# Two-layer graph neural network with mean and gated-maximum neighbour aggregation

A Trainium2 kernel in raw Bass, and a series of changes to it. Each change is traced through the code, then its result is given.

The kernel holds node features in `x_nodes`, with `T` consecutive nodes per partition, and a padded copy of the edge sources in `src_pad`. The sync queue loads these with plain transfers, and the Pool queue performs the indirect gathers and scatters that find each node's edges, reorder nodes by degree and fetch neighbour rows. The vector engine computes indices, layer norms and maxima, the scalar engine evicts and activates, and the tensor engine forms the products and sums. Everything is ordered by hand-counted semaphores: each transfer adds 16 to its semaphore, and the vector queue numbers many of its own steps on `s_dve` through `Steps`. There `done` only counts an instruction, while `link` counts it and then waits until every step so far has completed.

## The inputs

The reference program's inputs, by name, type and shape:

~~~text
x: float32 [12500, 64]
src: int32 [412500]
dst: int32 [412500]
L0_gnn_W_self: float32 [64, 64]
L0_gnn_W_neigh: float32 [64, 64]
L0_gnn_b: float32 [64]
L1_gnn_We1: float32 [128, 128]
L1_gnn_be1: float32 [128]
L1_gnn_We2: float32 [128, 1]
L1_gnn_be2: float32 [1]
L1_gnn_Wn1: float32 [192, 128]
L1_gnn_bn1: float32 [128]
L1_gnn_Wn2: float32 [128, 64]
L1_gnn_bn2: float32 [64]
~~~

## The kernel

This version passes the check below. Parts that the changes do not touch are left out, as marked.

~~~python
from contextlib import ExitStack
import concourse.bass as bass
from concourse import mybir
F32 = mybir.dt.float32
BF16 = mybir.dt.bfloat16
I32 = mybir.dt.int32
ALU = mybir.AluOpType
ACT = mybir.ActivationFunctionType
AX = mybir.AxisListType
P = 128
EPS = 1e-5
SLOTS = 4
STAGES = 2
STAGE_COLS = 16
GROUP_COLS = STAGES * STAGE_COLS
PLACES = GROUP_COLS // SLOTS
STAGE_CHUNKS = STAGE_COLS // SLOTS
RUN = 64
BINS = 64
PARTS = 5
PCOLS = 2
REC = 4
PIECES = 3
PAIRS = P // 2
SUBS = 4
SUB_PAIRS = PAIRS // SUBS
BANK_PAIRS = 4
PAIR_GROUPS = PAIRS // BANK_PAIRS
BANK = 512
FAR = 128.0
XSEMS = 16
class Steps:
    def __init__(self, eng, sem, alone):
        self.eng, self.sem, self.alone, self.base, self.n = eng, sem, alone, 0, 0
    def done(self, ins):
        ins.then_inc(self.sem, 1)
        self.n += 1
    def wait(self):
        self.eng.wait_ge(self.sem, self.base + self.n)
    def link(self, ins):
        self.done(ins)
        self.wait()
    def link_alone(self, ins):
        self.done(ins)
        self.alone(self.eng, self.sem, self.base + self.n)
    def at(self, base):
        self.base, self.n = base, 0
    def now(self):
        return self.base + self.n
def gnn_kernel(nc, x, src, dst, w_self, w_neigh, b0, we1, be1, we2, be2, wn1, bn1, wn2, bn2, out):
    N, D = x.shape
    E = src.shape[0]
    H = we1.shape[1]
    T = -(-N // P)
    NP = T * P
    ZROW = NP
    NROWS = NP + 1
    FULL = N // T
    REST = N - FULL * T
    ROW = max(r for r in range(1, T * D // (PARTS * PCOLS) + 1) if E % r == 0)
    TOP = E // ROW
    PASS = PARTS * PCOLS
    SITER = -(-(T + 1) // PASS)
    SCOLS = SITER * PASS
    THALF = 7
    TITER = T // (2 * THALF)
    FIRST = 4 * THALF
    assert TITER * 2 * THALF == T and T <= P and THALF * (SLOTS + 1) >= GROUP_COLS
    SRC_ROWS = -(-(E + RUN) // RUN)
    SRC_PAD = SRC_ROWS * RUN - E
    MAXCOLS = E + T * (SLOTS + 1)
    MAXCHUNKS = MAXCOLS // SLOTS + T
    MAXBLOCKS = E // RUN + T + 1
    STREAM = (MAXCOLS // RUN + 3 + THALF) * RUN
    def dram(name, shape, dt):
        return nc.dram_tensor(name, shape, dt).ap()
# ... lines 77 to 80 left out
    WORDS = 2 * D + REC
    records = dram("records", (NP, WORDS), F32)
    stream = dram("stream", (P, STREAM), I32)
    WROW = D + H
    OWN = H + 2 * D
    own_rows = dram("own_rows", (P, T * OWN), F32)
    hA_table = dram("hA_table", (NROWS, WROW), F32)
    with ExitStack() as ctx:
        def sb(name, shape, dt=F32):
            return ctx.enter_context(nc.sbuf_tensor(name, shape, dt))
        def psum(name, shape):
            return ctx.enter_context(nc.psum_tensor(name, shape, F32))
        def sem(name):
            return ctx.enter_context(nc.semaphore(name))
# ... lines 95 to 123 left out
        HOT_LO, HOT_HI = 2 * SUB_PAIRS * P, 2 * SUB_PAIRS * 2 * T
# ... lines 125 to 127 left out
        counts = counts_f[:, :].bitcast(BF16).rearrange("p (a n t) -> p a n t", a=2, n=P)
        x_nodes = counts_f[:, 0:T * D].rearrange("p (t d) -> p t d", d=D)
        h_nodes = counts_f[:, T * D:2 * T * D].rearrange("p (t d) -> p t d", d=D)
        ring = counts_f[:, 0:(GROUP_COLS + SLOTS - 1) * WROW]
# ... lines 132 to 149 left out
        sstage = sb("sstage", [P, PARTS, PCOLS], I32)
        cols = sb("cols", [P, T])
        cols2 = sb("cols2", [P, T])
        cols3 = sb("cols3", [P, T])
        icols = sb("icols", [P, T], I32)
        icols2 = sb("icols2", [P, T], I32)
        top_deg = sb("top_deg", [P, 1])
        tile_i = sb("tile_i", [P, 1], I32)
        tile_rank = sb("tile_rank", [P, 1])
        classes = sb("classes", [P, 1])
        over = sb("over", [1, 1])
        bins = sb("bins", [P, T])
        bin_before = sb("bin_before", [P, BINS])
        iota_bin = sb("iota_bin", [P, BINS])
        iota_run = sb("iota_run", [P, RUN])
        iota_i = sb("iota_i", [P, RUN], I32)
        q_i = sb("q_i", [P, SCOLS], I32)
        bin_tot = sb("bin_tot", [P, BINS])
# ... lines 168 to 232 left out
        s_w = sem("s_w")
        s_x = sem("s_x")
        s_tab = sem("s_tab")
        s_dve = sem("s_dve")
        s_q = sem("s_q")
# ... lines 238 to 301 left out
        s_ownw = [sem(f"s_ownw{c}") for c in range(2)]
        s_hAw = [sem(f"s_hAw{c}") for c in range(2)]
        s_own = sem("s_own")
        s_finished = sem("s_finished")
        s_pre = sem("s_pre")
        s_act = sem("s_act")
        s_mirror = sem("s_mirror")
        s_cmax = sem("s_cmax")
        s_acc = sem("s_acc")
        s_z = sem("s_z")
        s_gate = sem("s_gate")
        s_msg = sem("s_msg")
        s_msgf = sem("s_msgf")
        s_hid = sem("s_hid")
        s_hids = sem("s_hids")
        s_outs = sem("s_outs")
        s_outw = [sem(f"s_outw{h}") for h in range(2)]
        def tile_word(eng, i, at, low, high):
            return eng.value_load(ctl[0:1, bass.ds(i, 1), at:at + 1].rearrange("p a b -> p (a b)"),
                                  min_val=low, max_val=high)
        def tile_slots(eng, i):
            return tile_word(eng, i, 0, SLOTS + 1, MAXCOLS), tile_word(eng, i, 1, 0, MAXCOLS)
        def tile_chunks(eng, i):
            return tile_word(eng, i, 5, 2, MAXCHUNKS), tile_word(eng, i, 6, 0, MAXCHUNKS)
        def tile_blocks(eng, i):
            return tile_word(eng, i, 2, 1, MAXBLOCKS), tile_word(eng, i, 3, 0, MAXBLOCKS)
        def tile_more(eng, i):
            return tile_word(eng, i, 8, 1, MAXBLOCKS), tile_word(eng, i, 9, 0, MAXBLOCKS)
        def groups(eng):
            return eng.value_load(tot[0:1, 1:2], min_val=1, max_val=MAXCOLS // GROUP_COLS + 1)
        def highest_degree(eng):
            return eng.value_load(tot[0:1, 2:3], min_val=0, max_val=E)
        def at_tile(t, i, lo=0, hi=None):
            hi = t.shape[2] if hi is None else hi
            return t[:, bass.ds(i, 1), lo:hi].rearrange("p a b -> p (a b)")
        def wait_alone(eng, s, value):
            eng.wait_ge(s, value)
            eng.sem_inc(s_passed, 1)
        TAB_DMAS = 16 * 3
        X_DMAS = 16 * (3 if REST else 2)
        W_DMAS = 16 * 14
        H0_DMAS = 16 * (1 + 2 * TITER)
        block = ctx.enter_context(nc.Block())
        @block.gpsimd
        def _(pool):
            pool.iota(q_i[:, :], pattern=[[1, SCOLS]], base=0, channel_multiplier=T).then_inc(s_const, 1)
            pool.iota(iota_i[:, :], pattern=[[1, RUN]], base=0, channel_multiplier=0).then_inc(s_const, 1)
            pool.iota(tile_i[:, :], pattern=[[0, 1]], base=1, channel_multiplier=P).then_inc(s_const, 1)
            pool.iota(iota_p[:, :], pattern=[[1, P]], base=0, channel_multiplier=0).then_inc(s_const, 1)
            pool.wait_ge(s_zero, 1)
            pool.affine_select(out=ident[:, :], in_=ones[:, :], compare_op=ALU.is_equal, fill=0.0, base=0,
                               pattern=[[-1, P]], channel_multiplier=1).then_inc(s_const, 1)
            pool.iota(merge_max[:, :], pattern=[[0, T // THALF], [RUN, THALF]], base=0,
                      channel_multiplier=0).then_inc(s_const, 1)
            pool.affine_select(out=upper[:, :], in_=ones[:, :], compare_op=ALU.is_gt, fill=0.0, base=0,
                               pattern=[[1, P]], channel_multiplier=-1).then_inc(s_const, 1)
            def gather(to, table, idx, axis=0):
                return pool.indirect_dma_start(to, None, table, bass.IndirectOffsetOnAxis(ap=idx, axis=axis))
            with pool.Fori(0, SITER) as it:
                for a in range(PARTS):
                    wait_alone(pool, s_idx, it * PARTS + a + 1)
                    for k in range(PCOLS):
                        gather(got[:, a, k, :], dst_rows, sstage[:, a, k:k + 1]).then_inc(s_got[a], 16)
            with pool.Fori(0, TITER) as it:
                for h in range(2):
                    wait_alone(pool, s_rec, 6 * it + 3 * h + 3)
                    for k in range(THALF):
                        pool.indirect_dma_start(
                            records[:, :], bass.IndirectOffsetOnAxis(
                                ap=rank_rec[:, h, k, WORDS:WORDS + 1].bitcast(I32), axis=0),
                            rank_rec[:, h, k, 0:WORDS], None).then_inc(s_recw[h], 16)
            pool.wait_ge(s_tab, TAB_DMAS)
            with pool.Fori(0, TITER) as it:
                for h in range(2):
                    wait_alone(pool, s_tidx, 2 * it + h + 1)
                    for k in range(THALF):
                        gather(runs[:, h, k, :], src_pad[:, :], tstage[:, h, k, 1:2], axis=1).then_inc(s_land[h], 16)
            pool.wait_ge(s_ctl, 4)
# ... lines 380 to 392 left out
                            for s in range(SLOTS):
                                col = (c * SLOTS + s) % STAGE_COLS
                                gather(places[:, c * SLOTS + s, :], table[:, :],
                                       stage[:, h, col:col + 1]).then_inc(ly.got[c], 16)
            pool.wait_ge(s_h0w, H0_DMAS)
            with pool.If(highest_degree(pool) > RUN):
                with pool.Fori(0, T) as i:
                    n, before = tile_more(pool, i)
                    with pool.Fori(0, n) as b:
                        wait_alone(pool, s_xidx, before + b + 2)
                        for k in range(RUN):
                            gather(ring0[:, k, :], h0_table[:, :], xidx[:, k:k + 1]).then_inc(s_xgot[k % XSEMS], 16)
            with pool.Fori(0, T // 2) as j:
                for c in range(2):
                    wait_alone(pool, s_abs, j * 4 + (2 * c + 2))
                    pool.indirect_dma_start(
                        hA_table[:, :], bass.IndirectOffsetOnAxis(ap=node_id[:, c, 0:1], axis=0),
                        node[:, c, H + D:H + D + WROW], None).then_inc(s_hAw[c], 16)
            for c in range(2):
                pool.wait_ge(s_hAw[c], 16 * (T // 2))
            gather_layer(l1, hA_table, ring1, s_row, 16)
            with pool.Fori(0, TITER) as it:
                for h in range(2):
                    wait_alone(pool, s_outs, 4 * it + 2 * h + 2)
                    for k in range(THALF):
                        pool.indirect_dma_start(
                            out[:, :], bass.IndirectOffsetOnAxis(ap=out_idx[:, h, k, 0:1], axis=0),
                            out_rows[:, h, k, :], None, bounds_check=N - 1,
                            oob_is_err=False).then_inc(s_outw[h], 16)
            for h in range(2):
                pool.wait_ge(s_outw[h], 16 * THALF * TITER)
        @block.sync
        def _(sp):
            with nc.allow_non_contiguous_dma(reason="every ROW-th entry of the sorted list"):
                sp.dma_start(dst_top[:], dst_rows[:, 0:1].rearrange("a b -> (a b)")).then_inc(s_topd, 16)
            sp.wait_ge(s_topd, 16)
            sp.dma_start(top_i[:, :], dst_top[:].unsqueeze(0).to_broadcast([P, TOP])).then_inc(s_top, 16)
            sp.wait_ge(s_zero, 2)
            by = FULL // 16 * 16
            sp.dma_start(x_nodes[0:by], x[0:by * T, :].rearrange("(p t) d -> p t d", p=by)).then_inc(s_x, 16)
            sp.dma_start(x_nodes[by:FULL], x[by * T:FULL * T, :].rearrange("(p t) d -> p t d", p=FULL - by)).then_inc(s_x, 16)
            if REST:
                sp.dma_start(x_nodes[FULL:FULL + 1, 0:REST], x[FULL * T:N, :].unsqueeze(0)).then_inc(s_x, 16)
            flat_src = src_pad.rearrange("a b -> (a b)")
            even = E // P * P
            sp.dma_start(flat_src[0:even].rearrange("(a b) -> a b", a=P),
                         src[0:even].rearrange("(a b) -> a b", a=P)).then_inc(s_tab, 16)
            sp.dma_start(flat_src[even:E].unsqueeze(0), src[even:E].unsqueeze(0)).then_inc(s_tab, 16)
            sp.dma_start(flat_src[E:E + SRC_PAD].unsqueeze(0), src_tail[0:1, :]).then_inc(s_tab, 16)
            for h in range(2):
                sp.wait_ge(s_recw[h], 16 * THALF * TITER)
            ranks = records.rearrange("(p t) w -> p t w", p=P)
            sp.dma_start(ranked_f[:, 0:FIRST, :], ranks[:, 0:FIRST, 2 * D:WORDS]).then_inc(s_rank[0], 16)
            sp.wait_ge(s_rank[0], 16)
            sp.dma_start(ranked_f[:, FIRST:T, :], ranks[:, FIRST:T, 2 * D:WORDS]).then_inc(s_rank[1], 16)
            sp.wait_ge(s_ctl, 4)
            sp.sem_inc(s_rfree, 2)
            def write_tiles(it, h):
                _, before = tile_slots(sp, it * (2 * THALF) + h * THALF)
                wait_alone(sp, s_mask, it * (2 * THALF) + (h + 1) * THALF)
                sp.dma_start(stream[:, bass.ds(before, THALF * RUN)], runs_m[:, h, :]).then_inc(s_wr, 16)
                wait_alone(sp, s_wr, it * 32 + 16 * (h + 1))
                sp.sem_inc(s_rfree, 1)
            with sp.Fori(0, TITER - 1) as it:
                for h in range(2):
                    write_tiles(it, h)
            for h in range(2):
                write_tiles(TITER - 1, h)
            with sp.If(highest_degree(sp) > RUN):
                with sp.Fori(0, T) as i:
                    n, before = tile_blocks(sp, i)
                    _, slots_before = tile_slots(sp, i)
                    with sp.Fori(0, n) as b:
                        wait_alone(sp, s_blkm, before + b + 1)
                        col = nc.s_assert_within(slots_before + b * RUN, 0, STREAM - RUN,
                                                 skip_runtime_bounds_check_because="a tile's blocks start before its end")
                        sp.dma_start(stream[:, bass.ds(col, RUN)], runs_m[:, 0, 0:RUN]).then_inc(s_blkw, 16)
                        wait_alone(sp, s_blkw, (before + b + 1) * 16)
            slots = sp.value_load(tot[0:1, 0:1], min_val=T, max_val=MAXCOLS)
            sp.dma_start(stream[:, bass.ds(slots, RUN)], zcols[:, :]).then_inc(s_wr, 16)
            sp.wait_ge(s_wr, 16 * (T // THALF + 1))
            def relay_layer(ly, mirror):
                n = groups(sp)
                with sp.Fori(0, n) as g:
                    for h in range(STAGES):
                        for c in range(STAGE_CHUNKS * h, STAGE_CHUNKS * (h + 1)):
# ... lines 479 to 497 left out
            def load_edges(t, c):
                _, before = tile_slots(sp, t)
                sp.dma_start(win[:, c, :], stream[:, bass.ds(before, RUN)]).then_inc(s_win[c], 16)
            def load_nodes(t, c):
                sp.dma_start(xh[:, c, :], records_by_tile[:, bass.ds(t, 1), 0:2 * D].rearrange("p a w -> p (a w)")
                             ).then_inc(s_xh[c], 16)
# ... lines 504 to 517 left out
                    load_nodes(q * 2 + (c - 2), c)
            for c in range(2):
                sp.wait_ge(s_x1, T + c - 3)
                load_nodes(T - 2 + c, c)
            for h in range(STAGES):
                sp.dma_start(stage[:, h, :], stream[:, h * STAGE_COLS:(h + 1) * STAGE_COLS]).then_inc(l1.staged[h], 16)
            relay_layer(l1, True)
        @block.vector
        def _(v):
            st = Steps(v, s_dve, wait_alone)
            def bc(t, n):
                return t.unsqueeze(2).to_broadcast([t.shape[0], t.shape[1], n])
            def bc_mid(t, n):
                return t.unsqueeze(1).to_broadcast([t.shape[0], n, t.shape[1]])
            v.memset(ones[:, :], 1.0).then_inc(s_zero, 1)
            st.done(v.memset(zeros[:, :], 0.0))
            st.done(v.memset(one1[:, :], 1.0))
            st.done(v.memset(src_tail[:, :], 0))
            st.done(v.memset(runs_m[:, :, :], ZROW))
            st.done(v.memset(zcols[:, :], ZROW))
            st.done(v.memset(eps_col[:, :], EPS))
            st.done(v.memset(rec[:, :, :], 0))
            st.done(v.memset(iota_hi2[:, :, :, :], -1.0))
            st.done(v.memset(hT[D:D + 1, :], 1.0))
            st.link(v.memset(x_nodes[96:P], 0.0))
            v.memset(stats[:, :], 0.0).then_inc(s_zero, 1)
            v.wait_ge(s_const, 7)
            st.link(v.tensor_copy(q_node[:, :], q_i[:, :]))
            v.tensor_scalar(q_mid[:, :], q_node[:, :], -0.5, None, ALU.add).then_inc(s_q, 1)
            v.wait_ge(s_top, 16)
            v.tensor_copy(top[:, :], top_i[:, :]).then_inc(s_q, 1)
            st.done(v.tensor_copy(iota_bin[:, :], iota_i[:, 0:BINS]))
            st.done(v.tensor_copy(ident_b[:, :], ident[:, :]))
            st.done(v.tensor_copy(iota_lo2[:, :, :], bc(iota_p[:, :], 2)))
            for h in range(2):
                half = slice(h * (P // 2), (h + 1) * (P // 2))
                st.done(v.tensor_copy(iota_hi2[half, h, :, :], bc(iota_p[half, 0:T], 2)))
            st.done(v.tensor_copy(iota_run[:, :], iota_i[:, :]))
            st.done(v.tensor_copy(tile_rank[:, :], tile_i[:, :]))
            def rows_of(at, after):
                v.wait_ge(s_bal, after)
                st.link(v.tensor_scalar(row[:, at], balance[:, at], 0.5, TOP / 2 - 1, ALU.mult, ALU.add))
                st.link_alone(v.tensor_scalar(row[:, at], row[:, at], 0.0, None, ALU.max))
            def stage_rows(at, a):
                v.tensor_copy(sstage[:, a, :], row[:, at]).then_inc(s_idx, 1)
            def count(it, a):
                v.wait_ge(s_got[a], 16 * PCOLS * (it + 1))
                for k in range(PCOLS):
                    col = bass.ds(it * PASS + a * PCOLS + k, 1)
                    ins = v.tensor_scalar(below_out[:, k, :], got[:, a, k, :], q_node[:, col], 0.0, ALU.is_lt, ALU.add,
                                          accum_out=below[:, col])
                st.link_alone(ins)
            for a in range(PARTS):
                rows_of(slice(a * PCOLS, (a + 1) * PCOLS), (a + 1) * PCOLS)
                stage_rows(slice(a * PCOLS, (a + 1) * PCOLS), a)
            first, per = st.now(), 2 + PARTS
            with v.Fori(0, SITER - 1) as it:
                st.at(it * per + first)
                rows_of(bass.ds(it * PASS + PASS, PASS), it * PASS + 2 * PASS)
                for a in range(PARTS):
                    count(it, a)
                    stage_rows(bass.ds(it * PASS + PASS + a * PCOLS, PCOLS), a)
                assert st.n == per
            st.at(first + per * (SITER - 1))
            for a in range(PARTS):
                count(SITER - 1, a)
            st.link(v.scalar_tensor_tensor(out=start[:, :], in0=row[:, :], scalar=float(ROW), in1=below[:, :],
                                           op0=ALU.mult, op1=ALU.add))
            st.done(v.tensor_copy(rec[:, :, 0], q_i[:, 0:T]))
            st.done(v.tensor_copy(rec[:, :, 1], start[:, 0:T]))
            st.link(v.tensor_tensor(cols[:, :], start[:, 1:T + 1], start[:, 0:T], ALU.subtract))
            st.done(v.tensor_copy(rec[:, :, 2], cols[:, :]))
            st.link(v.tensor_scalar(bins[:, :], cols[:, :], float(BINS - 1), -1.0, ALU.min, ALU.mult))
            st.link(v.tensor_scalar(bins[:, :], bins[:, :], float(BINS - 1), None, ALU.add))
            st.link(v.tensor_tensor(onehot, bc(iota_bin[:, :], T), bc_mid(bins[:, :], BINS), ALU.is_equal))
            st.link(v.tensor_tensor_scan(order_flat, ones[:, 0:1].to_broadcast([P, BINS * T]), onehot_flat, 0.0,
                                         ALU.mult, ALU.add))
            st.done(v.memset(bin_before[:, 0:1], 0.0))
            st.link(v.tensor_copy(bin_before[:, 1:BINS], order[:, 0:BINS - 1, T - 1]))
            v.tensor_tensor(bin_tot[:, :], order[:, :, T - 1], bin_before[:, :], ALU.subtract).then_inc(s_bins, 1)
            st.link(v.tensor_reduce(top_deg[:, :], cols[:, :], AX.X, ALU.max))
            v.wait_ge(s_binp, 1)
            st.link(v.tensor_copy(bin_tot[:, :], ps_t[:, 0:BINS]))
            st.link(v.tensor_tensor_scan(bin_scan[:, :], ones[:, 0:BINS], bin_tot[:, :], 0.0, ALU.mult, ALU.add))
            v.tensor_scalar(below_out[:, 0, 0:BINS], bin_scan[:, :], tile_rank[:, 0:1], 0.0, ALU.is_lt, ALU.add,
                            accum_out=classes[:, 0:1]).then_inc(s_degf, 1)
            st.link(v.tensor_tensor(bin_scan[:, :], bin_scan[:, :], bin_tot[:, :], ALU.subtract))
            st.link(v.tensor_tensor(bin_off[:, :], bin_scan[:, :], ps_u[:, 0:BINS], ALU.add))
            st.link(v.tensor_tensor(bin_off[:, :], bin_off[:, :], bin_before[:, :], ALU.subtract))
            def rank_nodes(lo, hi):
# ... lines 608 to 612 left out
                st.link(v.tensor_copy(icols[:, at], cols2[:, at]))
                st.done(v.tensor_single_scalar(icols2[:, at], icols[:, at], P - 1, ALU.bitwise_and))
                st.link(v.tensor_single_scalar(icols[:, at], icols[:, at], P.bit_length() - 1, ALU.logical_shift_right))
                st.done(v.tensor_copy(cols2[:, at], icols2[:, at]))
                st.link(v.tensor_copy(cols3[:, at], icols[:, at]))
                st.link(v.scalar_tensor_tensor(out=cols[:, at], in0=cols2[:, at], scalar=float(T), in1=cols3[:, at],
                                               op0=ALU.mult, op1=ALU.add))
                st.link(v.tensor_copy(rec[:, at, 4], cols[:, at]))
            def stage_record(tiles_at, h):
                v.tensor_copy(rank_rec[:, h, :, 0:D], x_nodes[:, tiles_at, :]).then_inc(s_rec, 1)
                v.tensor_copy(rank_rec[:, h, :, D:2 * D], h_nodes[:, tiles_at, :]).then_inc(s_rec, 1)
                v.tensor_copy(rank_rec[:, h, :, 2 * D:].bitcast(I32), rec[:, tiles_at, :]).then_inc(s_rec, 1)
            def layer_norm_relu(rows, to, scratch, n, count):
                st.link(v.tensor_reduce(cols[:, 0:n], rows, AX.X, ALU.add))
                st.link(v.tensor_scalar(cols[:, 0:n], cols[:, 0:n], 1.0 / D, None, ALU.mult))
                st.link(v.tensor_tensor(to, rows, bc(cols[:, 0:n], D), ALU.subtract))
                st.link(v.tensor_tensor(scratch, to, to, ALU.mult))
                v.tensor_reduce(cols2[:, 0:n], scratch, AX.X, ALU.add).then_inc(s_var, 1)
                v.wait_ge(s_std, count)
                st.link(v.reciprocal(cols3[:, 0:n], cols3[:, 0:n]))
                st.link(v.tensor_tensor(to, to, bc(cols3[:, 0:n], D), ALU.mult))
                return v.tensor_scalar(to, to, 0.0, None, ALU.max)
            def first_h(tiles_at, count):
                layer_norm_relu(x_nodes[:, tiles_at, :], h_nodes[:, tiles_at, :], norm_scratch[:, :, :], THALF, count
                                ).then_inc(s_h0, 1)
                v.wait_ge(s_h0, count)
# ... lines 639 to 643 left out
            rank_nodes(0, 2 * THALF)
            v.wait_ge(s_x, X_DMAS)
            for h in range(2):
                first_h(slice(h * THALF, (h + 1) * THALF), h + 1)
# ... lines 648 to 660 left out
            v.wait_ge(s_mxr, 1)
            st.link(v.tensor_reduce(over[:, :], ps_h[0:1, P:2 * P], AX.X, ALU.max))
            st.link(v.tensor_copy(tot[:, 2:3], over[:, :]))
            st.link(v.tensor_scalar(over[:, :], over[:, :], float(1 - BINS), 0.0, ALU.add, ALU.max))
            st.link(v.tensor_scalar(crow[:, 1, :], ps_h[0:1, 0:T], 0.0, None, ALU.is_equal))
            st.link(v.tensor_tensor(crow[:, 1, :], crow[:, 1, :], over[:, :].to_broadcast([1, T]), ALU.mult))
            st.link(v.tensor_scalar(crow[:, 0, :], ps_h[0:1, 0:T], -1.0, float(BINS - 1), ALU.mult, ALU.add))
            st.link(v.tensor_tensor(crow[:, 0, :], crow[:, 0, :], crow[:, 1, :], ALU.add))
            def word_sums(value, at):
                st.link(v.tensor_copy(ctl[:, :, at], value))
                st.link(v.tensor_tensor_scan(crow[:, 3, :], one1[:, :], value, 0.0, ALU.mult, ALU.add))
                if at == 0:
                    st.link(v.tensor_copy(tot[:, 0:1], crow[:, 3, T - 1:T]))
                    st.link(v.tensor_scalar(cols[0:1, 1:2], crow[:, 3, T - 1:T], float(GROUP_COLS - 1), None, ALU.add))
                    st.link(v.tensor_copy(tot[:, 3:4], cols[0:1, 1:2]))
                    st.link(v.tensor_single_scalar(tot[:, 1:2], tot[:, 3:4], GROUP_COLS.bit_length() - 1,
                                                   ALU.logical_shift_right))
                st.link(v.tensor_tensor(crow[:, 3, :], crow[:, 3, :], value, ALU.subtract))
                st.link(v.tensor_copy(ctl[:, :, at + 1], crow[:, 3, :]))
            def rounded_up(value, unit, to, at_least):
                st.link(v.tensor_scalar(crow[:, 3, :], value, float(unit - 1), None, ALU.add))
                st.link(v.tensor_copy(irow[:, 0, :], crow[:, 3, :]))
                st.link(v.tensor_single_scalar(irow[:, 1, :], irow[:, 0, :], unit.bit_length() - 1,
                                               ALU.logical_shift_right))
                st.link(v.tensor_copy(to, irow[:, 1, :]))
                st.link(v.tensor_scalar(to, to, float(at_least), None, ALU.max))
            st.link(v.tensor_scalar(crow[:, 1, :], crow[:, 0, :], float(SLOTS + 1), None, ALU.max))
            word_sums(crow[:, 1, :], 0)
            halves = crow[:, 3, :].rearrange("p (h t) -> p h t", t=THALF)
# ... lines 690 to 694 left out
            word_sums(crow[:, 2, :], 2)
            st.link(v.tensor_scalar(crow[:, 2, :], crow[:, 2, :], -1.0, 1.0, ALU.add, ALU.max))
            word_sums(crow[:, 2, :], 8)
            rounded_up(crow[:, 1, :], SLOTS, crow[:, 2, :], 2)
# ... lines 699 to 706 left out
            def stage_tiles(tiles_at, h):
                v.tensor_copy(tstage[:, h, :, :], ranked[:, tiles_at, 0:2]).then_inc(s_tidx, 1)
# ... lines 709 to 712 left out
            def mask(got, to, rest, steps, scratch):
                steps.link(v.tensor_tensor(scratch[0], scratch[1], rest, ALU.is_lt))
                steps.link(v.scalar_tensor_tensor(out=scratch[0], in0=got, scalar=float(-ZROW), in1=scratch[0],
                                                  op0=ALU.add, op1=ALU.mult))
                return v.tensor_scalar(to, scratch[0], float(ZROW), None, ALU.add)
            def take_tiles(it, h):
                wait_alone(v, s_land[h], 16 * THALF * (it + 1))
                wait_alone(v, s_rfree, 2 * it + h + 1)
                first_tile = it * (2 * THALF) + h * THALF
                st.link(v.tensor_tensor(valid[:, :, :], bc_mid(iota_run[:, :], THALF),
                                        bc(deg[:, bass.ds(first_tile, THALF)], RUN), ALU.is_lt))
                st.link_alone(v.scalar_tensor_tensor(out=valid[:, :, :], in0=runs[:, h, :, :], scalar=float(-ZROW),
# ... lines 725 to 734 left out
            st.link(v.tensor_copy(deg[:, FIRST:T], ranked[:, FIRST:T, 2]))
            st.link(v.tensor_scalar(rdeg[:, :], deg[:, :], 1.0, None, ALU.max))
            st.link(v.reciprocal(rdeg[:, :], rdeg[:, :]))
            first, per = st.now(), 2 * 2
# ... lines 739 to 749 left out
            with v.If(highest_degree(v) > RUN):
                wait_alone(v, s_wr, 16 * (T // THALF))
                with v.Fori(0, T) as i:
                    n, before = tile_blocks(v, i)
                    gen.at((before * 4) + (i * 2))
                    gen.done(v.tensor_copy(offset, at_tile(ranked, i, 1, 2)))
                    gen.link_alone(v.tensor_copy(left, at_tile(ranked, i, 2, 3)))
                    with v.Fori(0, n) as b:
# ... lines 758 to 761 left out
                        mask(runs[:, 0, 0, :], runs_m[:, 0, 0:RUN], left.to_broadcast([P, RUN]), gen,
                             (valid[:, 0, :], iota_run[:, :])).then_inc(s_blkm, 1)
                        gen.done(v.tensor_scalar(offset, offset, float(RUN), None, ALU.add))
                        gen.link(v.tensor_scalar(left, left, float(-RUN), None, ALU.add))
                        wait_alone(v, s_blkm, before + b + 1)
# ... lines 767 to 770 left out
            with v.If(highest_degree(v) > RUN):
                with v.Fori(0, T) as i:
# ... lines 773 to 775 left out
                    with v.Fori(0, n) as b:
# ... lines 777 to 779 left out
                        mask(xwin[:, :], xidx[:, :], left.to_broadcast([P, RUN]), more,
                             (valid[:, 0, :], iota_run[:, :])).then_inc(s_xidx, 1)
                        for k in range(XSEMS):
                            wait_alone(v, s_xgot[k], e * (16 * RUN // XSEMS))
# ... lines 784 to 790 left out
            def edge_ids(q):
                for c in range(2):
                    v.wait_ge(s_win[c], q * 16 + 16)
                ids = win[:, :, :].rearrange("p c k -> p (c k)")
                st.done(v.tensor_tensor(past[:, :, :], bc_mid(iota_run[:, :], 2),
                                        bc(deg[:, bass.ds(q * 2, 2)], RUN), ALU.is_ge))
                st.link_alone(v.tensor_scalar(quot[:, :], ids, 1.0 / T, 0.25 / T, ALU.mult, ALU.add))
# ... lines 798 to 806 left out
                def twice(t):
                    return t.rearrange("p (c k) -> p c k", c=2).unsqueeze(2).to_broadcast([P, 2, 2, RUN])
                v.tensor_tensor(idx_lo[:, :, :, :], twice(quot[:, :]), twice(low[:, :]),
                                ALU.subtract).then_inc(s_prep, 1)
                v.tensor_copy(idx_hi[:, :, :, :], twice(rem[:, :])).then_inc(s_prep, 1)
            def hot_rows(q, c, s):
# ... lines 813 to 816 left out
                for which, hot, iota, n in ((0, hot_lo, iota_lo2[:, :, :], P),
                                            (1, hot_hi, iota_hi2[:, :, :, :].rearrange("p h t e -> p (h t) e"), 2 * T)):
                    ids = val[:, c, which, s * SUB_PAIRS:(s + 1) * SUB_PAIRS].rearrange("p (b e) -> p b e", e=2)
                    shape = [P, SUB_PAIRS // 2, n, 2]
                    v.tensor_tensor(hot[:, s & 1, :, :, :], ids.unsqueeze(2).to_broadcast(shape),
                                    iota.unsqueeze(1).to_broadcast(shape), ALU.is_equal).then_inc(s_hot, 1)
            def mean_of(q, c):
                wait_alone(v, s_acc0, q * 2 + (c + 1))
# ... lines 825 to 832 left out
            def new_x(q, c):
# ... lines 834 to 836 left out
                v.scalar_tensor_tensor(out=node[:, c, H:H + D], in0=ps_y[:, 0:D], scalar=0.0, in1=xh[:, c, 0:D],
                                       op0=ALU.max, op1=ALU.add).then_inc(s_x1, 1)
                wait_alone(v, s_x1, q * 2 + (c + 1))
                st.link_alone(v.bn_stats(stats[:, :], node[:, c, H:H + D]))
                v.bn_aggr(mv[:, :], stats[:, :]).then_inc(s_var1, 1)
            def new_h(q, c):
# ... lines 843 to 846 left out
                if not isinstance(q, int) or q:
                    wait_alone(v, s_hAw[c], q * 16)
                v.tensor_scalar(node[:, c, H + D:H + 2 * D], normed[:, :], 0.0, None, ALU.max).then_inc(s_h1, 1)
                v.tensor_copy(node_id[:, c, :], at_tile(ranked, q * 2 + c, 0, 1)).then_inc(s_h1, 1)
            def phase(q, c, new=True, ids=True, mean=True, last=True):
# ... lines 852 to 889 left out
            def own_at(i, lo, hi):
                return own[:, bass.ds(i & 3, 1), lo:hi]
            def rows_at(slot):
                return ring1[:, bass.ds(slot & (GROUP_COLS - 1), SLOTS), :]
            def pre_act(slot, i):
                v.wait_ge(l1.landed, slot + SLOTS)
                v.tensor_tensor(pre[:, :, :], rows_at(slot)[:, :, D:WROW],
                                own_at(i, 0, H).to_broadcast([P, SLOTS, H]), ALU.add).then_inc(s_pre, 1)
            def weigh(w):
                v.wait_ge(s_pre, w + 1)
                v.scalar_tensor_tensor(out=act_w[:, :, :], in0=pre[:, :, :], scalar=0.0,
                                       in1=bc_mid(we2_rows[:, :], SLOTS), op0=ALU.max, op1=ALU.mult).then_inc(s_act, 1)
            def score(w):
                v.wait_ge(s_act, w + 1)
                v.tensor_reduce(z[:, :], act_w[:, :, :], AX.X, ALU.add).then_inc(s_z, 1)
            def message(w, slot):
                v.wait_ge(s_gate, w + 1)
                v.wait_ge(s_msgf, w + 1)
                v.tensor_tensor(msg[:, :, :], rows_at(slot)[:, :, 0:D], bc(gate[:, :], D),
                                ALU.mult).then_inc(s_msg, 1)
            def chunk_maximum(w):
                v.wait_ge(s_msg, w + 1)
                v.wait_ge(s_acc, w + 1)
                v.tensor_reduce(chunk_max[:, :], msg[:, :, :].rearrange("p s d -> p d s"), AX.X,
                                ALU.max).then_inc(s_cmax, 1)
            def maximum(w):
                v.wait_ge(s_cmax, w + 1)
                v.tensor_tensor(cat[:, 0:D], cat[:, 0:D], chunk_max[:, :], ALU.max).then_inc(s_acc, 1)
            def finish(i):
                v.wait_ge(l1.y, i + 1)
                st.link(v.tensor_tensor(last_sum[:, :], ps_y[:, 0:D],
                                        own_at(i, H + D, H + 2 * D).rearrange("p a b -> p (a b)"), ALU.add))
                v.tensor_tensor(at_tile(out_ranked, i), last_sum[:, :],
                                own_at(i, H, H + D).rearrange("p a b -> p (a b)"), ALU.add).then_inc(s_finished, 1)
# ... lines 924 to 931 left out
                def beside(w, slot, slot_before):
                    pre_act(slot, i)
                    message(w - 1, slot_before)
                    weigh(w)
                    chunk_maximum(w - 1)
                    score(w)
                    maximum(w - 1)
# ... lines 939 to 966 left out
            def stage_out(tiles_at, h):
                v.tensor_copy(out_rows[:, h, :, :], out_ranked[:, tiles_at, :]).then_inc(s_outs, 1)
                v.tensor_copy(out_idx[:, h, :, :], ranked[:, tiles_at, 0:2]).then_inc(s_outs, 1)
# ... lines 970 to 981 left out
        def _(act):
            def load(to, frm):
                act.dma_start(to, frm).then_inc(s_w, 16)
# ... lines 985 to 997 left out
            load(w_n2[:, :], wn2[:, :])
            load(b0_row[:, :], b0[:].unsqueeze(0))
            load(bn2_row[:, :], bn2[:].unsqueeze(0))
            load(bn1_col[:, :], bn1[:].unsqueeze(1))
            load(be2_col[:, :], be2[:].unsqueeze(0).to_broadcast([P, 1]))
            load(we2_rows[:, :], we2.rearrange("h a -> a h").to_broadcast([P, H]))
            load(w_ab[D:D + 1, H:2 * H], be1[:].unsqueeze(0))
            act.wait_ge(s_zero, 2)
            load(w_ab[D:D + 1, 0:H], zeros[0:1, 0:H])
# ... lines 1007 to 1018 left out
            def edge_values(q, k):
                wait_alone(act, s_tr, q * 2 + (k + 1))
                if not isinstance(q, int) or q * 2 + k >= 2:
                    wait_alone(act, s_hot, q * (4 * SUBS) + (k - 1) * (2 * SUBS))
                by_parity = ps_idx.rearrange("p (w n e) -> p w n e", w=2, e=2)
                for h in range(2):
                    half = slice(h * (P // 2), (h + 1) * (P // 2))
                    act.activation(val[half, k & 1, :, :], by_parity[half, :, :, h], ACT.Copy).then_inc(s_val, 1)
            def evict(q, c, g):
                wait_alone(act, s_pairs, q * (2 * PAIR_GROUPS) + (c * PAIR_GROUPS + g + 1))
                if g == 0 and (not isinstance(q, int) or q):
                    wait_alone(act, s_acc0, q * 2 + (c - 1))
                nodes = slice(2 * BANK_PAIRS * g, 2 * BANK_PAIRS * (g + 1))
                act.activation(counts[:, c, nodes, :].rearrange("p (b h) t -> p b (h t)", h=2),
                               ps_pairs[g & 1][:, :].rearrange("p (b w) -> p b w", b=BANK_PAIRS)[:, :, 0:2 * T],
                               ACT.Copy).then_inc(s_count, 1)
            def h1_copy(q, c):
                wait_alone(act, s_h1T, q * 2 + (c + 1))
                act.activation(hT[0:D, :], ps_t[0:D, 2 * P:3 * P], ACT.Copy).then_inc(s_h1Ts, 1)
            def ab_copies(q, c):
                wait_alone(act, s_ab, q * 2 + (c + 1))
                act.activation(node[:, c, OWN:OWN + H], ps_y[:, BANK // 2:BANK // 2 + H], ACT.Copy).then_inc(s_abs, 1)
                act.activation(node[:, c, 0:H], ps_y[:, BANK // 2 + H:BANK], ACT.Copy).then_inc(s_abs, 1)
            def own_store(q, c):
                wait_alone(act, s_abs, q * 4 + (2 * c + 2))
                act.dma_start(own_rows[:, bass.ds(q * (2 * OWN) + c * OWN, OWN)], node[:, c, 0:OWN]
                              ).then_inc(s_ownw[c], 16)
            def cat_copy(q, c):
                wait_alone(act, s_catT, q * 2 + (c + 1))
                act.activation(catT[:, :], ps_t[:, P:2 * P], ACT.Copy).then_inc(s_catTs, 1)
            def root(q, c):
                wait_alone(act, s_var1, q * 2 + (c + 1))
                act.activation(std[:, :], mv[:, 1:2], ACT.Sqrt, bias=eps_col[:, 0:1]).then_inc(s_std1, 1)
# ... lines 1052 to 1082 left out
            def load_own(i, at):
                act.dma_start(own[:, bass.ds(at, 1), :].rearrange("p a w -> p (a w)"),
                              own_rows[:, bass.ds(i * OWN, OWN)]).then_inc(s_own, 16)
# ... lines 1086 to 1120 left out
            def sum_start():
                pe.matmul(ps_sum[:, 0:D], zeros[0:1, 0:P], zeros[0:1, 0:D], start=True, stop=False,
                          skip_group_check=True)
            def sum_add(rows):
                return pe.matmul(ps_sum[:, 0:D], ident[:, :], rows, start=False, stop=False, skip_group_check=True)
            def sum_stop():
                return pe.matmul(ps_sum[:, 0:D], zeros[0:1, 0:P], zeros[0:1, 0:D], start=False, stop=True,
                                 skip_group_check=True)
            def edge_transposes(q, k):
                wait_alone(pe, s_prep, (q + k // 2) * 2 + 2)
                for w, ids in ((0, idx_lo), (1, idx_hi)):
                    last = pe.transpose(ps_idx[:, w * P:(w + 1) * P],
                                        ids[:, k & 1, :, :].rearrange("p h k -> p (h k)"), ident_b[:, :])
                last.then_inc(s_tr, 1)
# ... lines 1135 to 1145 left out
            def sums(c, lo, hi):
                for t in range(lo, hi):
                    last = pe.matmul(ps_acc[c][:, 0:PIECES * D], counts[:, c, :, t], pieces[:, t, :],
                                     start=t == 0, stop=t == T - 1)
                if hi == T:
                    last.then_inc(s_acc0, 1)
            def h1_transpose(q, c):
                wait_alone(pe, s_h1, q * 4 + (2 * c + 2))
                pe.transpose(ps_t[0:D, 2 * P:3 * P], node[:, c, H + D:H + 2 * D], ident[:, :]).then_inc(s_h1T, 1)
            def ab(q, c):
                wait_alone(pe, s_h1Ts, q * 2 + (c + 1))
                pe.matmul(ps_y[:, BANK // 2:BANK], hT[:, :], w_ab[:, :], start=True, stop=True).then_inc(s_ab, 1)
            def cat_transpose(q, c):
                wait_alone(pe, s_cat, q * 4 + (2 * c + 2))
                pe.transpose(ps_t[:, P:2 * P], cat[:, :], ident[:, :]).then_inc(s_catT, 1)
            def product(q, c):
                wait_alone(pe, s_catTs, q * 2 + (c + 1))
                if not isinstance(q, int) or q * 2 + c:
                    wait_alone(pe, s_abs, q * 4 + 2 * c)
                pe.matmul(ps_y[:, 0:D], catT[:, :], w_cat[:, :], start=True, stop=False)
                pe.matmul(ps_y[:, 0:D], ones[0:1, 0:P], b0_row[:, :], start=False, stop=True).then_inc(s_y, 1)
# ... lines 1167 to 1235 left out
_INS = ['x', 'src', 'dst', 'L0_gnn_W_self', 'L0_gnn_W_neigh', 'L0_gnn_b', 'L1_gnn_We1', 'L1_gnn_be1', 'L1_gnn_We2',
        'L1_gnn_be2', 'L1_gnn_Wn1', 'L1_gnn_bn1', 'L1_gnn_Wn2', 'L1_gnn_bn2']
def kernel(**inputs):
# ... lines 1239 to 1244 left out
    for name in _INS:
        a = _np.ascontiguousarray(inputs[name])
        arrays[f"in_{name}_dram"] = a
        args.append(nc.dram_tensor(f"in_{name}_dram", a.shape, _mybir.dt.from_np(a.dtype), kind="ExternalInput").ap())
    args.append(nc.dram_tensor("out_dram", inputs['x'].shape, _mybir.dt.float32, kind="ExternalOutput").ap())
# ... lines 1250 to 1253 left out
~~~

## The check

Each version is built for the chip and then run in the instruction-level simulator with its race detector on. The run must end, and the outputs must be finite and agree with the reference within bounds. A version can fail by a data race (a PSUM bank conflict among them), a semaphore race, a deadlock, NaN or inf, wrong values, a read of memory that it has not written, or a refusal by the build. The simulator fills memory that was never written with NaN and refuses most reads of bytes that still belong to an earlier tile.

## Change 1, to the kernel above

~~~diff
--- before.py
+++ after.py
@@ -337,8 +337,8 @@
         def wait_alone(eng, s, value):
             eng.wait_ge(s, value)
             eng.sem_inc(s_passed, 1)
-        TAB_DMAS = 16 * 3
-        X_DMAS = 16 * (3 if REST else 2)
+        TAB_DMAS = 16 * 2
+        X_DMAS = 16 * (2 if REST else 1)
         W_DMAS = 16 * 14
         H0_DMAS = 16 * (1 + 2 * TITER)
         block = ctx.enter_context(nc.Block())
@@ -428,16 +428,11 @@
             sp.wait_ge(s_topd, 16)
             sp.dma_start(top_i[:, :], dst_top[:].unsqueeze(0).to_broadcast([P, TOP])).then_inc(s_top, 16)
             sp.wait_ge(s_zero, 2)
-            by = FULL // 16 * 16
-            sp.dma_start(x_nodes[0:by], x[0:by * T, :].rearrange("(p t) d -> p t d", p=by)).then_inc(s_x, 16)
-            sp.dma_start(x_nodes[by:FULL], x[by * T:FULL * T, :].rearrange("(p t) d -> p t d", p=FULL - by)).then_inc(s_x, 16)
+            sp.dma_start(x_nodes[0:FULL], x[0:FULL * T, :].rearrange("(p t) d -> p t d", p=FULL)).then_inc(s_x, 16)
             if REST:
                 sp.dma_start(x_nodes[FULL:FULL + 1, 0:REST], x[FULL * T:N, :].unsqueeze(0)).then_inc(s_x, 16)
             flat_src = src_pad.rearrange("a b -> (a b)")
-            even = E // P * P
-            sp.dma_start(flat_src[0:even].rearrange("(a b) -> a b", a=P),
-                         src[0:even].rearrange("(a b) -> a b", a=P)).then_inc(s_tab, 16)
-            sp.dma_start(flat_src[even:E].unsqueeze(0), src[even:E].unsqueeze(0)).then_inc(s_tab, 16)
+            sp.dma_start(flat_src[0:E], src[:]).then_inc(s_tab, 16)
             sp.dma_start(flat_src[E:E + SRC_PAD].unsqueeze(0), src_tail[0:1, :]).then_inc(s_tab, 16)
             for h in range(2):
                 sp.wait_ge(s_recw[h], 16 * THALF * TITER)
~~~

The change loads the full rows of `x_nodes` with one transfer, copies `src` into `flat_src` with one transfer, and lowers `TAB_DMAS` and `X_DMAS` by one transfer each. Two things are to be checked: whether both constants equal what the remaining transfers add to `s_tab` and `s_x`, and whether the one-dimensional copy `flat_src[0:E]` from `src[:]` is accepted and fills that range.

Two transfers now add to `s_tab`, `flat_src[0:E]` and the tail `flat_src[E:E + SRC_PAD]`, which gives 32; `TAB_DMAS` is `16 * 2`. On `s_x` there is the transfer into `x_nodes[0:FULL]` and, with `REST`, the one into partition `FULL`: 32 or 16, which is `16 * (2 if REST else 1)`. The Trainium skill, page "DMA: Bandwidth & Descriptors", says that a transfer brings its semaphore to the full 16 however many engines carry it, so a partition count that is no multiple of 16 leaves the sum unchanged. Each wait asks for the whole total and passes only when all its transfers have landed.

`src` is one-dimensional with `E` entries, and `flat_src` is `src_pad` flattened by `rearrange("a b -> (a b)")`. Both sides are contiguous ranges of `E` entries of equal shape, and the kernel already moves a one-dimensional list into `dst_top[:]`. The tail starts at `E`, so nothing is left unwritten. In `x_nodes`, partition `p` receives rows `p * T` to `p * T + T - 1` for every `p` below `FULL`.

Verdict: it passes the check.

Result: the version passed the check.

## Change 2, on top of change 1

~~~diff
--- before.py
+++ after.py
@@ -432,7 +432,10 @@
             if REST:
                 sp.dma_start(x_nodes[FULL:FULL + 1, 0:REST], x[FULL * T:N, :].unsqueeze(0)).then_inc(s_x, 16)
             flat_src = src_pad.rearrange("a b -> (a b)")
-            sp.dma_start(flat_src[0:E], src[:]).then_inc(s_tab, 16)
+            even = E // P * P
+            sp.dma_start(flat_src[0:even].rearrange("(a b) -> a b", a=P),
+                         src[0:even].rearrange("(a b) -> a b", a=P)).then_inc(s_tab, 16)
+            sp.dma_start(flat_src[even:E].unsqueeze(0), src[even:E].unsqueeze(0)).then_inc(s_tab, 16)
             sp.dma_start(flat_src[E:E + SRC_PAD].unsqueeze(0), src_tail[0:1, :]).then_inc(s_tab, 16)
             for h in range(2):
                 sp.wait_ge(s_recw[h], 16 * THALF * TITER)
~~~

The change splits the copy of `src` into `flat_src` into two transfers at `even` and leaves `TAB_DMAS` at two transfers. Two things are to be checked: whether the ranges `0:even` and `even:E` together write each entry of `flat_src[0:E]`, and whether reaching `TAB_DMAS` on `s_tab` means that every write of `src_pad` has landed before the gathers into `runs`.

`even` is `E // P * P`. The first transfer writes `flat_src[0:even]` from the same range of `src`, with both sides viewed as `P` equal rows, and the second writes `flat_src[even:E]` from `src[even:E]`. The ranges meet at `even` and end at `E`, where the `src_tail` transfer begins, so each entry is written once and with its own value.

These three transfers each carry `then_inc(s_tab, 16)`, 48 together. `TAB_DMAS` is still `16 * 2`, so `pool.wait_ge(s_tab, TAB_DMAS)` asks for 32. The sync queue issues the three one after another with no wait between them, and issue order does not fix the order in which transfers complete. The first and second can supply 32, and so can the second and third, with the remaining transfer still in flight.

The loop behind that wait gathers from `src_pad[:, :]` into `runs`. The count of 32 no longer identifies which writes have landed, so the wait is a semaphore race.

Verdict: it fails with a semaphore race.

Result: the version failed with a semaphore race.

~~~text
SemaphoreRace: Pool (I-180) waits for semaphore $107 s_tab >= 32, which can be met by SP (I-814) (incremented it to 16), SP (I-815) (incremented it to 32) and also by SP (I-815) (incremented it to 32), SP (I-816) (incremented it to 48): on hardware the wait may pass after either.
~~~

## Change 3, on top of change 1

This one passes the check and is taken as given; later changes start from it.

~~~diff
--- before.py
+++ after.py
@@ -548,7 +548,10 @@
                 half = slice(h * (P // 2), (h + 1) * (P // 2))
                 st.done(v.tensor_copy(iota_hi2[half, h, :, :], bc(iota_p[half, 0:T], 2)))
             st.done(v.tensor_copy(iota_run[:, :], iota_i[:, :]))
-            st.done(v.tensor_copy(tile_rank[:, :], tile_i[:, :]))
+            st.link(v.tensor_copy(tile_rank[:, :], tile_i[:, :]))
+            st.link(v.max(out=cols[:, 0:8], in_=iota_run[:, :]))
+            st.link(v.match_replace(out=iota_run[:, :], in_to_replace=cols[:, 0:8], in_values=iota_run[:, :], imm_value=0.0))
+            st.link(v.tensor_copy(iota_run[:, :], iota_i[:, :]))
             def rows_of(at, after):
                 v.wait_ge(s_bal, after)
                 st.link(v.tensor_scalar(row[:, at], balance[:, at], 0.5, TOP / 2 - 1, ALU.mult, ALU.add))
~~~

## Change 4, on top of change 3

~~~diff
--- before.py
+++ after.py
@@ -548,7 +548,7 @@
                 half = slice(h * (P // 2), (h + 1) * (P // 2))
                 st.done(v.tensor_copy(iota_hi2[half, h, :, :], bc(iota_p[half, 0:T], 2)))
             st.done(v.tensor_copy(iota_run[:, :], iota_i[:, :]))
-            st.link(v.tensor_copy(tile_rank[:, :], tile_i[:, :]))
+            st.done(v.tensor_copy(tile_rank[:, :], tile_i[:, :]))
             st.link(v.max(out=cols[:, 0:8], in_=iota_run[:, :]))
             st.link(v.match_replace(out=iota_run[:, :], in_to_replace=cols[:, 0:8], in_values=iota_run[:, :], imm_value=0.0))
             st.link(v.tensor_copy(iota_run[:, :], iota_i[:, :]))
~~~

The change replaces `st.link` by `st.done` on the copy into `tile_rank`, which stands between the copy into `iota_run` and the `max` of it. Two things are to be checked: whether the `tile_rank` write is waited for before `classes` is computed from it, and whether the write of `iota_run` is complete, by a wait, before `v.max` reads it.

The copy into `tile_rank` is step 18 on `s_dve`. The link around `v.max` waits for 19, a value that needs all nineteen increments, and `classes` is computed from `tile_rank[:, 0:1]` many links later. The `tile_rank` write is covered.

The copy into `iota_run` is step 17, also a `st.done`. The last wait on `s_dve` before it is the one of the `q_node` link, for 11; the wait on `s_top` in between concerns a transfer by the sync queue. `st.link` calls `done` on an instruction already issued and only then waits, so its wait protects what follows `v.max` and not `v.max` itself. Steps 12 to 18 are thus all unawaited when `v.max` reads `iota_run`, and place in the vector queue does not make a write visible to a later read.

One Vector instruction, the `tile_rank` copy, lies between write and read, and such a gap removed the stale reads measured on the chip; the race detector does not count it and asks for a wait or an explicit drain. By its rule the read of `iota_run` races with the copy.

Verdict: it fails with a data race.

Result: the version failed with a data race.

~~~text
RaceCondition: Single-core race (core 0)
READ(iota_run) without proper synchronization with prior op WRITE(iota_run) which is DVE instruction #21, but this READ is only synchronized with DVE instructions through #13.
Prior Instruction I-1467 : DVE TensorCopy out=[dt.float32@iota_run_set:[[64, 128], [1, 64]]] in=[dt.int32@iota_i_set:[[64, 128], [1, 64]]]  update:S[s_dve]++1
Current Instruction I-1469 : DVE Max out=[dt.float32@cols_set:[[98, 128], [1, 8]]] in=[dt.float32@iota_run_set:[[64, 128], [1, 64]]]  update:S[s_dve]++1
~~~
